# A change to a kernel

A Trainium2 kernel in raw Bass. Each change is traced through the code before it is run; then its result is given, and at the end why.

## The inputs

From the reference program:

~~~python
kernel_name = 'mk_adj_preln_d2_adj_256_a7e1ba'
~~~

The reference program's inputs, by name, type and shape:

~~~text
x: float32 [8, 2048, 256]
adj: int32 [2048, 2048]
L0_gnn_Wq: float32 [256, 256]
L0_gnn_bq: float32 [256]
L0_gnn_Wk: float32 [256, 256]
L0_gnn_bk: float32 [256]
L0_gnn_Wv: float32 [256, 256]
L0_gnn_bv: float32 [256]
L0_gnn_Wo: float32 [256, 256]
L0_gnn_bo: float32 [256]
L0_gnn_gamma: float32 [256]
L0_gnn_beta: float32 [256]
L1_gnn_W: float32 [256, 256]
L1_gnn_a: float32 [128]
~~~

## The kernel

This version passes the check below. Parts that the changes do not touch are left out, as marked.

~~~python
import math
import concourse.bass as bass
from concourse import mybir
from contextlib import ExitStack
ALU = mybir.AluOpType
ACT = mybir.ActivationFunctionType
AX_X = mybir.AxisListType.X
F32 = mybir.dt.float32
F16 = mybir.dt.float16
I32 = mybir.dt.int32
U8 = mybir.dt.uint8
RMAX = bass.bass_isa.ReduceOp.max
P = 128
IW = 512
CHUNK = 256
CLIP = 10.0
EPS = 1e-5
ALPHA = 0.2
BEHIND = 2
LAG = 2
EBUF = 8
# ... lines 22 to 28 stand in the diff
    D = F // 4
    PAIRS = F // (2 * D)
    IB = N // IW
# ... lines 32 to 37 stand in the diff
    G_B = G_QK + G_QK + G_V
    J_B = G_WO + G_TR
    T_IB, T_PR, T_B = NT, IB * NT, PAIRS * IB * NT
    C_IB, C_PR, C_B = NCH, IB * NCH, PAIRS * IB * NCH
    CUT_FIRST, CUT_OTHER = (set(), {1, 3, 5, 7, 9, 11, 13}), {3, 7, 11}
    ADD_FIRST, ADD_OTHER = ({NCH - 1}, {NCH - 1}), set(range(NCH)) - {1, 3, 5}
    assert all(NT - 1 not in s for s in (*CUT_FIRST, CUT_OTHER))
    assert all(NCH - 1 in s for s in (*ADD_FIRST, ADD_OTHER)) and BEHIND <= JC
# ... lines 46 to 54 left out
        before = ib * len(other) + len([t for t in other if t <= upto])
# ... lines 56 to 64 left out
    with ExitStack() as ctx_:
        def sb(name, shape, dt):
            return ctx_.enter_context(nc.sbuf_tensor(name, shape, dt))
        def sem(name):
            return ctx_.enter_context(nc.semaphore(name))
        mask = sb("a_mask", [P, NT, N], U8)
        h = sb("a_h", [P, NT, F], F32)
        xr = sb("a_xr", [P, NT, F], F32)
        o = sb("a_o", [P, NT, F], F32)
        hT = sb("a_hT", [P, KT, N], F32)
        v = sb("a_v", [P, NT, F], F32)
        ctxT = sb("a_ctxT", [P, PAIRS, N], F32)
        q_st = sb("a_q_st", [P, 2, N], F16)
        kh_st = sb("a_kh_st", [P, 2, N], F16)
        kl_st = sb("a_kl_st", [P, 2, N], F16)
        e = sb("a_e", [P, EBUF, 2, IW], F32)
        q_hi, q_lo, k_hi, k_lo = (e[:, EBUF // 2 + i, :, :].rearrange("p a n -> p (a n)").bitcast(F16)
                                  for i in range(4))
        wq, wk = sb("a_wq", [P, KT, F], F32), sb("a_wk", [P, KT, F], F32)
        wv, wo = sb("a_wv", [P, KT, F], F32), sb("a_wo", [P, KT, F], F32)
        bq_c, bk_c = sb("a_bq", [P, PAIRS], F32), sb("a_bk", [P, PAIRS], F32)
        bv_r, bo_r = sb("a_bv", [P, F], F32), sb("a_bo", [P, F], F32)
        gamma_r, beta_r = sb("a_gamma", [P, F], F32), sb("a_beta", [P, F], F32)
        both = sb("a_both", [P, 2, 2, IW], F32)
# ... lines 89 to 93 left out
        part = sb("a_part", [P, IW], F32)
        ident = sb("a_ident", [P, P], F32)
        ones = sb("a_ones", [P, D], F32)
        stats = sb("a_stats", [P, NT, 6], F32)
        mv = sb("a_mv", [P, NT, 2], F32)
        rstd_x, shift_x = sb("a_rstd_x", [P, NT], F32), sb("a_shift_x", [P, NT], F32)
        rstd_r, shift_r = sb("a_rstd_r", [P, NT], F32), sb("a_shift_r", [P, NT], F32)
        rstd_o = sb("a_rstd_o", [P, NT], F32)
        sc = ctx_.enter_context(nc.psum_tensor("a_sc", [P, 4, IW], F32))
        num = ctx_.enter_context(nc.psum_tensor("a_num", [P, 2, IW], F32))
        den = ctx_.enter_context(nc.psum_tensor("a_den", [P, IW], F32))
        pj = ctx_.enter_context(nc.psum_tensor("a_pj", [P, IW], F32))
# ... lines 106 to 111 stand in the diff
        x1_stored = sem("a_x1_stored")
        stats_made = sem("a_stats_made")
        waited = sem("a_waited")
        mv_ready = sem("a_mv_ready")
        pool_step = sem("a_pool_step")
        rstd_ready = sem("a_rstd_ready")
        shift_ready = sem("a_shift_ready")
# ... lines 119 to 141 left out
        ln_ready = sem("a_ln_ready")
        inverse_ready = sem("a_inverse_ready")
        chunk_free = sem("a_chunk_free")
        ctx_added = sem("a_ctx_added")
        ctx_done = sem("a_ctx_done")
        post_step = sem("a_post_step")
        out_ready = sem("a_out_ready")
# ... lines 149 to 154 stand in the diff
            return b * G_B + G_FIRST
        def g_qk_next(b):
            return b * G_B + G_FIRST + G_QK
        def g_v_next(b):
            return b * G_B + G_FIRST + G_QK + G_QK
        def j_wo(b):
            return b * J_B - G_WO
        def j_tr(b, first):
            return 0 if first else b * J_B
        @block.sync
        def _(sp):
            sp.dma_start(h[:], rows_of(x, 0)).then_inc(x_in, 16)
            for w, src in ((wq, wqT), (wk, wkT), (wv, wvT), (wo, woT)):
                sp.dma_start(w[:], src.rearrange("(k p) n -> p k n", p=P)).then_inc(weights_in, 16)
            for c, src in ((bq_c, bq), (bk_c, bk), (bv_c, bv_cols)):
# ... lines 170 to 179 stand in the diff
                    mine = slice(hd * D, (hd + 1) * D)
                    for dst, src in ((kh_st, k_hi), (kl_st, k_lo)):
                        sp.dma_start(dst[0:D, hd, :], src[mine, :]).then_inc(k_stacked, 16)
                        sp.dma_start(dst[D:P, hd, :], src[mine, :]).then_inc(k_stacked, 16)
                for cols, free, done in ((slice(0, IW), IB + 1, q_begun), (slice(IW, N), 2 * IB, q_stacked)):
                    sp.wait_ge(group_free, g + 4 + free)
                    for hd in range(2):
                        mine = slice(hd * D, (hd + 1) * D)
                        sp.dma_start(q_st[0:D, hd, cols], q_hi[mine, cols]).then_inc(done, 16)
                        sp.dma_start(q_st[D:P, hd, cols], q_lo[mine, cols]).then_inc(done, 16)
            def store(b):
                sp.wait_ge(out_ready, b + 1)
                sp.sem_inc(waited, 1)
                sp.dma_start(rows_of(x1, b), o[:]).then_inc(x1_stored, 16)
# ... lines 194 to 216 left out
        def _(pool):
            pool.memset(ident[:], 0.0).then_inc(pool_step, 1)
            pool.memset(ones[:], 1.0).then_inc(const_ready, 1)
# ... lines 220 to 226 left out
            def make_rstd(k, rstd):
                pool.wait_ge(mv_ready, k + 1)
                pool.sem_inc(waited, 1)
                nc.gpsimd.tensor_scalar(rstd[:], mv[:, :, 1], EPS, None, ALU.add).then_inc(pool_step, 1)
                pool.wait_ge(pool_step, k + 3)
                nc.gpsimd.tensor_tensor(rstd[:], rstd[:], half_neg.broadcast_to([P, NT]), ALU.pow).then_inc(rstd_ready, 1)
            def batch(b, first, nxt):
# ... lines 234 to 238 left out
                nc.gpsimd.tensor_tensor(o[:], o[:], spread(bo_r[:], NT), ALU.add).then_inc(bias_added, 1)
                nc.gpsimd.tensor_tensor(xr[:], xr[:], spread(beta_r[:], NT), ALU.add).then_inc(bias_added, 1)
# ... lines 241 to 247 left out
        def _(act):
            nc.scalar.preload_act_table_set("natural_log_exp_and_others")
            act.sem_inc(ln_ready, 1)
            def make_h(t):
                nc.scalar.activation(h[:, t, :], h[:, t, :], ACT.Relu, bias=shift_x[:, t:t + 1],
                                     scale=rstd_x[:, t:t + 1]).then_inc(h_ready, 1)
            def make_o(t):
                nc.scalar.activation(o[:, t, :], xr[:, t, :], ACT.Relu, bias=shift_r[:, t:t + 1],
                                     scale=rstd_r[:, t:t + 1]).then_inc(o_ready, 1)
            def high_halves(first, pr):
                for g in range(G_QK):
                    to, bias = ((k_hi, bk_c), (q_hi, bq_c))[g // IB]
                    act.wait_ge(group_ready, first + g + 1)
                    nc.scalar.activation(to[:, (g % IB) * IW:(g % IB + 1) * IW], sc[:, g % 4, :], ACT.Identity,
                                         bias=bias[:, pr:pr + 1]).then_inc(hi_ready, 1)
            def invert(done):
                act.wait_ge(den_made, done + 3)
                act.wait_ge(ctx_added, done + 1)
                nc.scalar.activation(part[:], den[:], ACT.Ln, bias=lo_sum).then_inc(ln_ready, 1)
                act.wait_ge(ln_ready, done + 2)
                nc.scalar.activation(part[:], part[:], ACT.Exp, scale=-1.0).then_inc(inverse_ready, 1)
# ... lines 269 to 272 left out
            def scale_v_sums(b):
                act.wait_ge(v_sum_ready, b + 1)
                for pr in range(PAIRS):
                    last = nc.scalar.activation(v_sum[:, pr, :], den[:, pr * NCH:(pr + 1) * NCH], ACT.Identity,
                                                bias=bv_lo[:, pr:pr + 1], scale=LO)
                last.then_inc(v_sum_made, 1)
            def attend(b, pr, nxt):
                t0, c0 = b * T_B + pr * T_PR, b * C_B + pr * C_PR
                def block_of(ib, first):
                    for jt in range(NT):
# ... lines 283 to 287 left out
                        nc.scalar.activation(e[:, jt % EBUF, :, :], sc[:, 2 * (jt % 2):2 * (jt % 2) + 2, :],
                                             ACT.Exp, scale=float(D) ** -0.5).then_inc(exp_ready, 1)
# ... lines 290 to 316 left out
                    high_halves(g_qk_next(b), 0)
                    scale_v_sums(b + 1)
            act.wait_ge(shift_ready, 1)
            for t in range(NT):
                make_h(t)
            act.wait_ge(weights_in, 176)
            high_halves(G_TR, 0)
# ... lines 324 to 330 stand in the diff
        @block.vector
        def _(dve):
            dve.sem_inc(group_free, 4)
            dve.sem_inc(chunk_free, 2)
            dve.sem_inc(ctx_added, 1)
            dve.sem_inc(behind_free, 1)
            def stats_of(src, t):
# ... lines 338 to 344 left out
            def make_shift(k):
                dve.wait_ge(rstd_ready, k + 1)
                nc.vector.scalar_tensor_tensor(shift_x[:], mv[:, :, 0], -1.0, rstd_x[:], ALU.mult,
                                               ALU.mult).then_inc(shift_ready, 1)
# ... lines 349 to 351 left out
            def move_hT(first):
                for g in range(G_TR):
                    dve.wait_ge(group_ready, first + g + 1)
                    nc.vector.tensor_copy(hT[:, g % KT, (g // KT) * IW:(g // KT + 1) * IW],
                                          sc[:, g % 4, :]).then_inc(group_free, 1)
            def low_half(first, g, pr, halves):
                hi, lo, bias = ((k_hi, k_lo, bk_c), (q_hi, q_lo, bq_c))[g // IB]
                cols = slice((g % IB) * IW, (g % IB + 1) * IW)
                dve.wait_ge(hi_ready, halves + g + 1)
                nc.vector.scalar_tensor_tensor(lo[:, cols], sc[:, g % 4, :], bias[:, pr:pr + 1],
                                               hi[:, cols], ALU.add, ALU.subtract).then_inc(group_free, 1)
            def move_v(first, g):
                dve.wait_ge(group_ready, first + g + 1)
                nc.vector.tensor_tensor(v[:, 2 * g:2 * g + 2, :], sc[:, g % 4, :].rearrange("p (a f) -> p a f", a=2),
                                        spread(bv_r[:], 2), ALU.add).then_inc(group_free, 1)
# ... lines 367 to 369 left out
            def weigh(b, pr, at, ib, jt):
# ... lines 371 to 377 left out
                nc.vector.scalar_tensor_tensor(slot, slot, HI - LO, spread(mask[:, jt, bass.ds(ib * IW, IW)], 2),
                                               ALU.min, ALU.mult).then_inc(p_ready, 1)
            def add_tiles(at, done, jt):
                dve.wait_ge(p_ready, at + 1)
                dve.wait_ge(den_made, done + 1)
                nc.vector.tensor_tensor(both[:, (jt // JC) % 2, :, :], e[:, (jt - 1) % EBUF, :, :], e[:, jt % EBUF, :, :],
                                        ALU.add).then_inc(both_ready, 1)
            def normalise(done, pr, c, cols, fresh):
                dve.wait_ge(p_used, EBUF + JC * (done + 1))
                dve.wait_ge(inverse_ready, done + 1)
                nc.vector.scalar_tensor_tensor(part[:], num[:, c % 2, :], v_sum[:, pr, c:c + 1],
                                               part[:], ALU.add, ALU.mult).then_inc(chunk_free, 1)
# ... lines 390 to 392 left out
                else:
                    nc.vector.tensor_tensor(cols, cols, part[:], ALU.add).then_inc(ctx_added, 1)
            def add_context(b, g, j):
                dve.wait_ge(behind_ready, j + 1)
                rows = o[:, 2 * g:2 * g + 2, :]
                nc.vector.tensor_tensor(rows, pj[:].rearrange("p (a f) -> p a f", a=2), rows,
                                        ALU.add).then_inc(behind_free, 1)
# ... lines 400 to 403 left out
            def move_hT_group(g, j):
                dve.wait_ge(behind_ready, j + 1)
                nc.vector.tensor_copy(hT[:, g % KT, (g // KT) * IW:(g // KT + 1) * IW], pj[:]).then_inc(behind_free, 1)
            def centre(t):
                nc.vector.scalar_tensor_tensor(o[:, t, :], o[:, t, :], mv[:, t, 0:1], gamma_r[:], ALU.subtract,
                                               ALU.mult).then_inc(post_step, 1)
            def finish(b, t):
                dve.wait_ge(post_step, b * NT + t + 1)
                return nc.vector.scalar_tensor_tensor(o[:, t, :], o[:, t, :], rstd_o[:, t:t + 1], xr[:, t, :],
                                                      ALU.mult, ALU.add)
            def attend(b, pr, first_b, nxt):
                t0, c0 = b * T_B + pr * T_PR, b * C_B + pr * C_PR
                end_last = pr == 0 and not first_b
                def block_of(ib, first, last):
                    for jt in range(NT):
                        if jt % JC == 0 and not (first and jt < LAG * JC):
                            c = jt // JC - LAG
                            cols = ctxT[:, pr, bass.ds((ib if c >= 0 else ib - 1) * IW, IW)]
# ... lines 422 to 459 left out
                for c in range(NCH - LAG, NCH):
                    normalise(c0 + C_PR - NCH + c, pr, c, ctxT[:, pr, N - IW:N], False)
# ... lines 462 to 491 left out
            dve.wait_ge(x_in, 16)
            for t in range(NT):
                stats_of(h, t)
            aggregate(0)
            make_shift(0)
            dve.wait_ge(shift_ready, 1)
            keep()
# ... lines 499 to 504 stand in the diff
                low_half(G_TR, g, 0, 0)
# ... lines 506 to 511 stand in the diff
            with dve.Fori(1, B - 1) as b:
                batch(b, False, True)
            batch(B - 1, False, False)
        @block.tensor
        def _(pe):
            pe.wait_ge(const_ready, 4)
            pe.sem_inc(p_used, EBUF)
# ... lines 519 to 521 left out
            def transpose_h(first, tiles):
                for g in range(G_TR):
                    group(first + g)
                    pe.wait_ge(h_ready, tiles + 4 * (g // KT) + 4)
# ... lines 526 to 530 left out
            def project_qk(first, pr, groups):
                for g in groups:
                    group(first + g)
                    w = (wk, wq)[g // IB]
                    for kt in range(KT):
                        last = nc.tensor.matmul(sc[:, g % 4, :], w[:, kt, pr * P:(pr + 1) * P],
                                                hT[:, kt, (g % IB) * IW:(g % IB + 1) * IW],
                                                start=(kt == 0), stop=(kt == KT - 1))
                    last.then_inc(group_ready, 1)
            def project_v(first):
                for g in range(G_V):
                    group(first + g)
                    for k in range(2):
                        t = 2 * g + k
                        for kt in range(KT):
                            last = nc.tensor.matmul(sc[:, g % 4, k * F:(k + 1) * F], hT[:, kt, t * P:(t + 1) * P],
                                                    wv[:, kt, :], start=(kt == 0), stop=(kt == KT - 1))
                    last.then_inc(group_ready, 1)
            def project_context(g, j):
                pe.wait_ge(behind_free, j + 1)
                for k in range(2):
                    t = 2 * g + k
                    for pr in range(PAIRS):
                        last = nc.tensor.matmul(pj[:, k * F:(k + 1) * F], ctxT[:, pr, t * P:(t + 1) * P],
                                                wo[:, pr, :], start=(pr == 0), stop=(pr == PAIRS - 1))
                last.then_inc(behind_ready, 1)
            def transpose_next(g, j):
                pe.wait_ge(behind_free, j + 1)
                for k in range(4):
                    last = nc.tensor.transpose(pj[:, k * P:(k + 1) * P],
                                               h[:, 4 * (g // KT) + k, (g % KT) * P:(g % KT + 1) * P], ident[:])
                last.then_inc(behind_ready, 1)
            def score(ib, jt):
                rows = slice(jt * P, (jt + 1) * P)
                for hd in range(2):
                    out = sc[:, 2 * (jt % 2) + hd, :]
                    q = q_st[:, hd, bass.ds(ib * IW, IW)]
                    nc.tensor.matmul(out, kh_st[:, hd, rows], q, start=True, stop=False)
                    last = nc.tensor.matmul(out, kl_st[:, hd, rows], q, start=False, stop=True)
                last.then_inc(scores_ready, 1)
            def sum_v(b):
                pe.wait_ge(h_summed, b + 1)
                for pr in range(PAIRS):
                    for kt in range(KT):
                        last = nc.tensor.matmul(den[:, pr * NCH:(pr + 1) * NCH], wv[:, kt, pr * P:(pr + 1) * P],
                                                h_sum[:, kt, :], start=(kt == 0), stop=(kt == KT - 1))
                last.then_inc(v_sum_ready, 1)
            def apply(at, done, jt, pr, inc):
# ... lines 579 to 582 left out
                for hd in range(2):
                    last = nc.tensor.matmul(num[hd * D:(hd + 1) * D, c, :],
                                            v[:, jt, pr * P + hd * D:pr * P + (hd + 1) * D],
# ... lines 586 to 588 left out
            def sum_added(done, c, added):
                pe.wait_ge(both_ready, added)
                pe.wait_ge(ln_ready, done + 1)
                for hd in range(2):
                    last = nc.tensor.matmul(den[hd * D:(hd + 1) * D, :], ones[:], both[:, c % 2, hd, :],
                                            start=True, stop=True)
                last.then_inc(den_made, 1)
            def sum_tiles(at, done, jt):
                pe.wait_ge(p_ready, at + 1)
                pe.wait_ge(ln_ready, done + 1)
                for k in range(JC):
                    for hd in range(2):
                        last = nc.tensor.matmul(den[hd * D:(hd + 1) * D, :], ones[:],
# ... lines 602 to 661 left out
            transpose_h(0, 0)
            pe.wait_ge(weights_in, 176)
            pe.wait_ge(group_free, G_TR + 4)
            project_qk(G_TR, 0, range(G_QK))
            project_v(G_TR + G_QK)
            sum_v(0)
            batch(0, True, True)
# ... lines 669 to 675 stand in the diff
    HW = 2 * IW
    FX = F + 2 * HEADS
    NH = KT * N // HW
    TB = NH * NT
    PB = 4
    TK = IW // P
# ... lines 682 to 687 stand in the diff
    for n in range(NH):
        for k in range(G_END):
            behind[n * NT + 2 + k].append(("end", n - 1, k))
    for i, t in enumerate((31, 32, 33, 37)):
        behind[t] += [("prep", 2 * i), ("prep", 2 * i + 1)]
    for i in range(G_PJ // 2):
        behind[38 + i] += [("prep", G_TR + 2 * i), ("prep", G_TR + 2 * i + 1)]
# ... lines 695 to 697 left out
    with ExitStack() as ctx_:
        def sb(name, shape, dt):
            return ctx_.enter_context(nc.sbuf_tensor(name, shape, dt))
        def sem(name):
            return ctx_.enter_context(nc.semaphore(name))
        mask = sb("b_mask", [P, NT, N], U8)
        hv = sb("b_hv", [P, NT, F], F32)
        u = sb("b_u", [P, NT, F], F32)
        hT = sb("b_hT", [P, KT, N], F32)
        sd = sb("b_sd", [P, NT, 2 * HEADS], F32)
        g32 = sb("b_g32", [P, NT, HEADS, 32], F32)
        r = sb("b_r", [P, HEADS, N], F32)
        p = sb("b_p", [P, PB, 2, HW], F32)
        xr = sb("b_xr", [P, 2, 2 * TK, P], F32)
        num_s = sb("b_num_s", [P, 2, 2, IW], F32)
        den_s = sb("b_den_s", [P, 2, IW], F32)
        y = sb("b_y", [P, 2 * TK, P], F32)
        neg = sb("b_neg", [P, 2 * TK, P], F32)
        wx = sb("b_wx", [P, KT, FX], F32)
# ... lines 717 to 726 stand in the diff
        q, q_next = sb("b_q", [P, HEADS, NT], F32), sb("b_q_next", [P, HEADS, NT], F32)
# ... lines 728 to 734 stand in the diff
        rstd, shift = sb("b_rstd", [P, NT], F32), sb("b_shift", [P, NT], F32)
        num = ctx_.enter_context(nc.psum_tensor("b_num", [P, 2, 2, IW], F32))
# ... lines 737 to 746 stand in the diff
        wx_ready = sem("b_wx_ready")
        x_in = sem("b_x_in")
        xr_in = [sem("b_xr_in0"), sem("b_xr_in1")]
        out_stored = [sem("b_out_stored0"), sem("b_out_stored1")]
        stats_made = sem("b_stats_made")
        waited = sem("b_waited")
        mv_ready = sem("b_mv_ready")
# ... lines 754 to 757 left out
        prep_free = sem("b_prep_free")
# ... lines 759 to 773 left out
        end_free = sem("b_end_free")
# ... lines 775 to 779 left out
        def groups_of(first, nxt):
            return [g for g in order if (nxt or g[0] == "end") and not (first and g[:2] == ("end", -1))]
        def bank_of(first, nxt):
            begin = G_PREP if first else G_PREP + len(groups_of(True, True))
            assert len(groups_of(False, True)) % 2 == 0
            return {g: (begin + i) % 2 for i, g in enumerate(groups_of(first, nxt))}
        def last_banks():
            used = G_PREP + len(groups_of(True, True)) + len(groups_of(False, False))
            return [(used + k) % 2 for k in range(G_END)]
        def batches(eng, batch):
            batch(0, True, True)
# ... lines 791 to 800 stand in the diff
            rows = dram[bass.ds(b, 1), (n % 2) * HW:(n % 2 + 1) * HW, (n // 2) * P:(n // 2 + 1) * P]
            return rows.rearrange("a (t p) f -> p (a t) f", p=P)
        @block.sync
        def _(sp):
# ... lines 805 to 814 stand in the diff
                sp.dma_start(s_dram, s_rows[:]).then_inc(s_out, 16)
                sp.wait_ge(s_out, 16 * b + 16)
                sp.sem_inc(waited, 1)
            def spread_s(b, heads):
                for hd in heads:
                    row = s_dram[hd * NT:(hd + 1) * NT, :].rearrange("(a t) p -> a (t p)", a=1)
                    sp.dma_start(r[:, hd, :], row.broadcast_to([P, N])).then_inc(s_in[hd], 16)
            def load_part(b, n, first):
# ... lines 823 to 825 left out
                sp.dma_start(xr[:, n % 2, :, :], part_of(x1, b, n)).then_inc(xr_in[n % 2], 16)
# ... lines 827 to 830 left out
            def batch(b, first, nxt):
# ... lines 832 to 836 left out
                if nxt:
                    sp.wait_ge(u_ready[1], b + 1)
                    sp.sem_inc(waited, 1)
                    sp.dma_start(hv[:], rows_of(x1, b + 1)).then_inc(x_in, 16)
# ... lines 841 to 863 left out
        def _(pool):
            pool.memset(ident[:], 0.0).then_inc(pool_step, 1)
            pool.memset(half_neg[:], -0.5).then_inc(pool_step, 1)
            pool.memset(ones[:], 1.0).then_inc(const_ready, 1)
# ... lines 868 to 871 left out
            with pool.Fori(0, B) as b:
                pool.wait_ge(mv_ready, b + 1)
                pool.sem_inc(waited, 1)
                nc.gpsimd.tensor_scalar(var_eps[:], mv[:, :, 1], EPS, None, ALU.add).then_inc(pool_step, 1)
# ... lines 876 to 881 left out
        def _(act):
            nc.scalar.preload_act_table_set("natural_log_exp_and_others")
            def make_h(b):
                act.wait_ge(shift_ready, b + 1)
                for t in range(NT):
                    nc.scalar.activation(hv[:, t, :], hv[:, t, :], ACT.Relu, bias=shift[:, t:t + 1],
                                         scale=rstd[:, t:t + 1]).then_inc(h_ready, 1)
            def move_group(b, k, bank):
                act.wait_ge(prep_ready, b * G_PREP + k + 1)
                if k < G_TR:
                    nc.scalar.activation(hT[:, k % KT, (k // KT) * IW:(k // KT + 1) * IW], pj[:, bank, :],
                                         ACT.Copy).then_inc(prep_free, 1)
                elif k < G_TR + G_PJ:
                    nc.scalar.activation(hv[:, k - G_TR, :], pj[:, bank, 0:F], ACT.Copy)
                    nc.scalar.activation(sd[:, k - G_TR, :], pj[:, bank, F:FX], ACT.Copy).then_inc(prep_free, 1)
# ... lines 897 to 903 stand in the diff
                    d = sd[:, :, HEADS + hd]
                    nc.scalar.activation(g[:, hd, :], d, ACT.Exp, bias=top_g[:, hd:hd + 1], scale=ALPHA)
                    last = nc.scalar.activation(q_next[:, hd, :], d, ACT.Exp, bias=top_q[:, hd:hd + 1],
                                                scale=1.0 - ALPHA)
                last.then_inc(gq_ready, 1)
            def make_r(b, heads):
                for hd in heads:
# ... lines 911 to 913 left out
                    nc.scalar.activation(r[:, hd, :], r[:, hd, :], ACT.Exp, scale=ALPHA - 1.0).then_inc(r_ready, 1)
            def copy_sums(b, n):
                act.wait_ge(p_used, PB + (b * NH + n + 1) * NT)
                nc.scalar.activation(den_s[:, n % 2, :], den[:, n % 2, :], ACT.Copy).then_inc(sums_copied, 1)
                nc.scalar.activation(num_s[:, n % 2, :, :], num[:, n % 2, :, :], ACT.Copy).then_inc(sums_copied, 1)
# ... lines 919 to 949 left out
            for k in range(G_PREP):
# ... lines 951 to 957 left out
        def _(dve):
            def stats_of(t):
                nc.vector.bn_stats(stats[:, t, :], hv[:, t, :]).then_inc(stats_made, 1)
# ... lines 961 to 966 left out
            def make_shift(b):
                dve.wait_ge(rstd_ready, b + 1)
                nc.vector.scalar_tensor_tensor(shift[:], mv[:, :, 0], -1.0, rstd[:], ALU.mult,
                                               ALU.mult).then_inc(shift_ready, 1)
            def take_s(b):
                dve.wait_ge(prep_free, b * G_PREP + G_TR + G_PJ)
# ... lines 973 to 975 left out
            def scale_top(b):
                dve.wait_ge(top_ready, b + 1)
                nc.vector.tensor_scalar(top_g[:], top[:], -ALPHA, None, ALU.mult)
                nc.vector.tensor_scalar(top_q[:], top[:], ALPHA - 1.0, None, ALU.mult).then_inc(tops_scaled, 1)
            def make_u(b, hd):
                dve.wait_ge(gq_ready, b + 1)
                cols = slice(hd * D, (hd + 1) * D)
                gain = g[:, hd, :].rearrange("p (t z) -> p t z", z=1)
                nc.vector.tensor_tensor(u[:, :, cols], hv[:, :, cols], gain.broadcast_to([P, NT, D]), ALU.mult)
                last = nc.vector.tensor_copy(g32[:, :, hd, :], gain.broadcast_to([P, NT, 32]))
                if hd % 2:
                    last.then_inc(u_ready[hd // 2], 1)
            def weigh(b, n, jt):
                dve.wait_ge(p_used, b * TB + n * NT + jt + 1)
                cols = slice((n % 2) * HW, (n % 2 + 1) * HW)
                for k in range(2):
                    hd = 2 * (n // 2) + k
                    last = nc.vector.scalar_tensor_tensor(p[:, jt % PB, k, :], r[:, hd, cols], q[:, hd, jt:jt + 1],
                                                          mask[:, jt, cols], ALU.max, ALU.mult)
# ... lines 995 to 1004 stand in the diff
                    nc.vector.tensor_tensor(y[:, ib * TK:(ib + 1) * TK, :].rearrange("p k (a d) -> p k a d", a=2),
# ... lines 1006 to 1011 stand in the diff
                dve.wait_ge(neg_exp, m + 1)
                nc.vector.scalar_tensor_tensor(y[:], y[:], 0.0, neg[:], ALU.max, ALU.add).then_inc(elu_step, 1)
                dve.wait_ge(xr_in[n % 2], 16 * (2 * b + n // 2) + 16)
                dve.wait_ge(elu_step, m + 1)
                part = xr[:, n % 2, :, :]
                nc.vector.scalar_tensor_tensor(part, y[:], -1.0, part, ALU.add, ALU.add).then_inc(out_ready, 1)
            def batch(b, first, nxt):
# ... lines 1019 to 1023 left out
                for n in range(NH):
                    if n % 2 == 0:
                        dve.wait_ge(r_ready, b * HEADS + n + 2)
                    for jt in range(NT):
                        weigh(b, n, jt)
                        i = n * NT + jt
                        if i in (4, 5):
                            make_u(b, i - 2)
                        if jt == 6 and not (first and n == 0):
                            bb, nn = (b, n - 1) if n else (b - 1, 3)
# ... lines 1034 to 1039 stand in the diff
                                    dve.wait_ge(x_in, 16 * b + 32)
                                stats_of(i - 10)
                            if i == 26:
                                aggregate(b + 1)
                            if i == 28:
                                make_shift(b + 1)
                            if i == 49:
                                take_s(b + 1)
# ... lines 1048 to 1058 left out
            for kt in range(KT):
                for part in range(2):
                    if n:
                        dve.wait_ge(wa_step, 2 * n)
                    nc.vector.tensor_tensor(wa[:], wx[:, kt, 0:F].rearrange("p (h d) -> p h d", h=HEADS),
                                            spread(a_r[:, part * D:(part + 1) * D], HEADS), ALU.mult).then_inc(wa_step, 1)
                    dve.wait_ge(wa_step, 2 * n + 1)
                    nc.vector.reduce_sum(wx[:, kt, F + part * HEADS:F + (part + 1) * HEADS], wa[:],
                                         axis=AX_X).then_inc(wa_step, 1)
                    n += 1
            dve.wait_ge(wa_step, 2 * n)
# ... lines 1070 to 1085 stand in the diff
            finish_sums(B - 1, 3, last_banks())
            finish_elu(B - 1, 3)
        @block.tensor
        def _(pe):
            def prepare(b, k, bank):
                if k < G_TR:
                    pe.wait_ge(h_ready, b * NT + 4 * (k // KT) + 4)
                    for i in range(4):
                        t = 4 * (k // KT) + i
                        last = nc.tensor.transpose(pj[:, bank, i * P:(i + 1) * P],
                                                   hv[:, t, (k % KT) * P:(k % KT + 1) * P], ident[:])
                elif k < G_TR + G_PJ:
                    t = k - G_TR
                    if t == 0:
                        pe.wait_ge(prep_free, b * G_PREP + G_TR)
                    for kt in range(KT):
                        last = nc.tensor.matmul(pj[:, bank, 0:FX], hT[:, kt, t * P:(t + 1) * P], wx[:, kt, :],
                                                start=(kt == 0), stop=(kt == KT - 1))
                elif k == ROWS:
                    pe.wait_ge(s_c_ready, b + 1)
                    pe.sem_inc(waited, 1)
                    last = nc.tensor.transpose(pj[0:HEADS * NT, bank, 0:P], s_c[:].rearrange("p h t -> p (h t)"),
# ... lines 1108 to 1114 stand in the diff
                pe.wait_ge(sums_copied, 2 * (b * NH + n) + min(k, 1) + 1)
                src = den_s[:, n % 2, :] if k == 0 else num_s[:, n % 2, k - 1, :]
                for i in range(TK):
                    last = nc.tensor.transpose(pj[:, bank, i * P:(i + 1) * P], src[:, i * P:(i + 1) * P], ident[:])
                last.then_inc(end_ready, 1)
            def released(b, group):
                if group[0] == "prep":
                    return prep_free, (b + 1) * G_PREP + group[1] + 1
                return end_free, (b * NH + group[1]) * G_END + group[2] + 1
            def batch(b, first, nxt):
                groups, at = groups_of(first, nxt), bank_of(first, nxt)
                if first:
                    before = [(prep_free, ROWS + 1), (prep_free, MEAN + 1)]
                else:
                    before = [released(b - 1, g_) for g_ in order[-2:]]
                frees = before + [released(b, g_) for g_ in groups]
                done = 0
# ... lines 1132 to 1156 stand in the diff
                        for ib in range(2):
# ... lines 1158 to 1170 stand in the diff
                                continue
                            pe.wait_ge(*frees[done])
                            done += 1
                            if g_[0] == "prep":
                                prepare(b + 1, g_[1], at[g_])
                            else:
                                bb, nn = (b, g_[1]) if g_[1] >= 0 else (b - 1, 3)
                                finish(bb, nn, g_[2], at[g_])
            pe.wait_ge(const_ready, 3)
            for k in range(G_TR):
                if k >= 2:
# ... lines 1182 to 1188 stand in the diff
                last.then_inc(mask_h_used, 1)
                if t == 0:
                    pe.wait_ge(wx_ready, 1)
                pe.wait_ge(prep_free, G_TR + t - 1)
                prepare(0, G_TR + t, (G_TR + t) % 2)
            for k in (ROWS, MEAN):
# ... lines 1195 to 1200 stand in the diff
                if k == 0:
                    pe.wait_ge(end_free, (B * NH - 1) * G_END)
                if k == 2:
                    pe.wait_ge(end_free, (B * NH - 1) * G_END + 1)
                finish(B - 1, 3, k, last_banks()[k])
def kernel(**inputs):
    import numpy as _np
    import concourse.bacc as _bacc
    from concourse import mybir as _mybir
# ... lines 1210 to 1212 left out
    def put(name, a):
        a = _np.ascontiguousarray(a)
        arrays[name] = a
        return nc.dram_tensor(name, a.shape, _mybir.dt.from_np(a.dtype), kind="ExternalInput").ap()
    x = _np.asarray(inputs["x"])
    B, N, F = x.shape
    f32 = _mybir.dt.float32
    x_d = put("x", x)
    adjT = put("adjT", _np.asarray(inputs["adj"]).T)
    wT = {k: put(f"w{k}T", _np.asarray(inputs[f"L0_gnn_W{k}"]).T) for k in "qkvo"}
    bc = {k: put(f"b{k}_cols", _np.asarray(inputs[f"L0_gnn_b{k}"]).reshape(F // P, P).T) for k in "qkv"}
    br = {k: put(f"b{k}", inputs[f"L0_gnn_b{k}"]) for k in "vo"}
# ... lines 1225 to 1233 stand in the diff
~~~

## The check

Each version is built for the chip and then run in the instruction-level simulator with its race detector on. The run must end, and the outputs must be finite and agree with the reference within bounds. A version can fail by a data race, a semaphore race, a deadlock, NaN or inf, wrong values, a read of memory that it has not written, or a refusal by the build. The simulator fills memory that was never written with NaN and refuses most reads of bytes that still belong to an earlier tile.

## Change 1, to the kernel above

~~~diff
--- before.py
+++ after.py
@@ -22,7 +22,7 @@
 def spread(ap, n):
     p, m = ap.shape
     return ap.rearrange("p (a m) -> p a m", a=1).broadcast_to([p, n, m])
-def layer0(nc, x, adjT, wqT, bq, wkT, bk, wvT, bv, bv_cols, woT, bo, gamma, beta, x1):
+def layer0(nc, x, adjT, wqT, bq, wkT, bk, wvT, bv, bv_cols, woT, bo, gamma, beta, near, x1):
     B, N, F = x.shape
     NT = N // P
     KT = F // P
@@ -32,6 +32,7 @@
     NCH = N // CHUNK
     JC = CHUNK // P
     assert PAIRS == KT == 2 and 2 * D == P and JC == 2 and NT % EBUF == 0
+    NEAR = NT // 2
     LO, HI = math.exp(-CLIP), math.exp(CLIP)
     G_TR, G_V, G_QK, G_WO = KT * NT // 4, NT // 2, 2 * IB, NT // 2
     G_FIRST = G_TR + G_QK + G_V
@@ -106,6 +107,7 @@
         weights_in = sem("a_weights_in")
         adj_in = [sem("a_adj_in0"), sem("a_adj_in1")]
         mask_built = sem("a_mask_built")
+        near_stored = [sem(f"a_near_stored{k}") for k in range(NEAR)]
         const_ready = sem("a_const_ready")
         x_in = sem("a_x_in")
         xr_in = sem("a_xr_in")
@@ -149,6 +151,8 @@
         block = ctx_.enter_context(nc.Block())
         def stage(t):
             return e[:, 2 * (t % 2):2 * (t % 2) + 2, :, :].rearrange("p a b n -> p (a b n)").bitcast(I32)
+        def near_tile(t):
+            return v[:, (t % NEAR) * 2:(t % NEAR) * 2 + 2, :].rearrange("p a f -> p (a f)").bitcast(U8)[:, 0:N]
         def rows_of(dram, b):
             return dram[bass.ds(b, 1), :, :].rearrange("a (t p) f -> p (a t) f", p=P)
         def g_qk1(b):
@@ -170,10 +174,15 @@
                 sp.dma_start(c[:], src).then_inc(weights_in, 16)
             for r, src in ((bv_r, bv), (bo_r, bo), (gamma_r, gamma), (beta_r, beta)):
                 sp.dma_start(r[:], src.rearrange("(a n) -> a n", a=1).broadcast_to([P, F])).then_inc(weights_in, 16)
+            def store_near(t):
+                sp.wait_ge(mask_built, 2 * (t + 1))
+                sp.dma_start(near[t * P:(t + 1) * P, :], near_tile(t)).then_inc(near_stored[t % NEAR], 16)
             for t in range(NT):
                 if t >= 2:
-                    sp.wait_ge(mask_built, t - 1)
+                    store_near(t - 2)
                 sp.dma_start(stage(t), adjT[t * P:(t + 1) * P, :]).then_inc(adj_in[t % 2], 16)
+            store_near(NT - 2)
+            store_near(NT - 1)
             def stack(g):
                 sp.wait_ge(group_free, g + 4 + IB)
                 for hd in range(2):
@@ -324,7 +333,7 @@
             act.wait_ge(const_ready, 4)
             act.wait_ge(bv_scaled, 1)
             scale_v_sums(0)
-            act.wait_ge(mask_built, NT)
+            act.wait_ge(mask_built, 2 * NT)
             with act.Fori(0, B - 1) as b:
                 batch(b, True)
             batch(B - 1, False)
@@ -499,6 +508,9 @@
             for t in range(NT):
                 dve.wait_ge(adj_in[t % 2], 16 * (t // 2 + 1))
                 nc.vector.tensor_scalar(mask[:, t, :], stage(t), 0.0, None, ALU.not_equal).then_inc(mask_built, 1)
+                if t >= NEAR:
+                    dve.wait_ge(near_stored[t % NEAR], 16)
+                nc.vector.tensor_scalar(near_tile(t), stage(t), 0.0, None, ALU.is_gt).then_inc(mask_built, 1)
             dve.wait_ge(weights_in, 176)
             move_hT(0)
             for g in range(G_QK):
@@ -506,6 +518,8 @@
             nc.vector.tensor_scalar(bv_lo[:], bv_c[:], CHUNK * LO, None, ALU.mult).then_inc(bv_scaled, 1)
             dve.wait_ge(group_free, G_TR + 4)
             sum_h()
+            for k in range(NEAR):
+                dve.wait_ge(near_stored[k], 32)
             for g in range(G_V):
                 move_v(G_TR + G_QK, g)
             batch(0, True, True)
@@ -669,7 +683,7 @@
             with pe.Fori(1, B - 1) as b:
                 batch(b, False, True)
             batch(B - 1, False, False)
-def layer1(nc, x1, adjT, w, a, s_dram, out):
+def layer1(nc, x1, near, w, a, s_dram, out):
     B, N, F = x1.shape
     NT, KT, D = N // P, F // P, F // 4
     HEADS = F // D
@@ -682,6 +696,7 @@
     G_TR, G_PJ = KT * NT // 4, NT
     G_PREP = G_TR + G_PJ + 2
     G_END = 3
+    M_IN = 4
     ROWS, MEAN = G_PREP - 2, G_PREP - 1
     assert NH == 4 and KT == 2 and NT == 16
     behind = {t: [] for t in range(TB)}
@@ -717,10 +732,11 @@
         a_r = sb("b_a", [P, 2 * D], F32)
         wa = sb("b_wa", [P, HEADS, D], F32)
         ident = sb("b_ident", [P, P], F32)
-        ones = sb("b_ones", [P, 32], F32)
+        ones = sb("b_ones", [P, P], F32)
         ones_h = sb("b_ones_h", [P, 1], F16)
         lone = sb("b_lone", [1, N], F32)
-        mean_v = sb("b_mean_v", [1, F], F32)
+        lone_c = sb("b_lone_c", [P, NT], F32)
+        mean_v, mean_next = sb("b_mean_v", [P, F], F32), sb("b_mean_next", [P, F], F32)
         s_c = sb("b_s_c", [P, HEADS, NT], F32)
         s_rows = sb("b_s_rows", [HEADS * NT, P], F32)
         g = sb("b_g", [P, HEADS, NT], F32)
@@ -728,7 +744,7 @@
         dmax = sb("b_dmax", [P, HEADS], F32)
         top = sb("b_top", [P, HEADS], F32)
         top_g, top_q = sb("b_top_g", [P, HEADS], F32), sb("b_top_q", [P, HEADS], F32)
-        rz = sb("b_rz", [P, TK, 2, 2], F32)
+        rz, den_c = sb("b_rz", [P, TK, 2, 2], F32), sb("b_den_c", [P, TK, 2, 2], F32)
         stats = sb("b_stats", [P, NT, 6], F32)
         mv = sb("b_mv", [P, NT, 2], F32)
         var_eps, half_neg = sb("b_var", [P, NT], F32), sb("b_half", [P, NT], F32)
@@ -737,10 +753,15 @@
         den = ctx_.enter_context(nc.psum_tensor("b_den", [P, 2, IW], F32))
         pj = ctx_.enter_context(nc.psum_tensor("b_pj", [P, 2, IW], F32))
         weights_in = sem("b_weights_in")
-        adj_in = [sem("b_adj_in0"), sem("b_adj_in1")]
+        mask_in = [sem(f"b_mask_in{k}") for k in range(M_IN)]
         mask_built = sem("b_mask_built")
         mask_h_used = sem("b_mask_h_used")
         lone_ready = sem("b_lone_ready")
+        lone_turned = sem("b_lone_turned")
+        lone_kept = sem("b_lone_kept")
+        den_ready = sem("b_den_ready")
+        y_step = sem("b_y_step")
+        mean_kept = sem("b_mean_kept")
         const_ready = sem("b_const_ready")
         pool_step = sem("b_pool_step")
         wa_step = sem("b_wa_step")
@@ -791,10 +812,8 @@
             with eng.Fori(1, B - 1) as b:
                 batch(b, False, True)
             batch(B - 1, False, False)
-        def stage(t):
-            return p[:, t % 2, :, :].rearrange("p a n -> p (a n)").bitcast(I32)
         def stage_h(t):
-            return p[:, 2 + t % 2, 0, :].bitcast(F16)
+            return p[:, t % PB, 0, :].bitcast(F16)
         def rows_of(dram, b):
             return dram[bass.ds(b, 1), :, :].rearrange("a (t p) f -> p (a t) f", p=P)
         def part_of(dram, b, n):
@@ -805,10 +824,9 @@
             sp.dma_start(hv[:], rows_of(x1, 0)).then_inc(x_in, 16)
             sp.dma_start(wx[:, :, 0:F], w.rearrange("(k p) n -> p k n", p=P)).then_inc(weights_in, 16)
             sp.dma_start(a_r[:], a.rearrange("(a n) -> a n", a=1).broadcast_to([P, 2 * D])).then_inc(weights_in, 16)
-            for t in range(NT):
-                if t >= 2:
-                    sp.wait_ge(mask_built, 2 * (t - 1))
-                sp.dma_start(stage(t), adjT[t * P:(t + 1) * P, :]).then_inc(adj_in[t % 2], 16)
+            for k in range(M_IN):
+                tiles = slice(k * NT // M_IN, (k + 1) * NT // M_IN)
+                sp.dma_start(mask[:, tiles, :], near.rearrange("(t p) n -> p t n", p=P)[:, tiles, :]).then_inc(mask_in[k], 16)
             def rows_out(b):
                 sp.wait_ge(prep_free, b * G_PREP + ROWS + 1)
                 sp.sem_inc(waited, 1)
@@ -897,7 +915,7 @@
                 elif k == ROWS:
                     nc.scalar.activation(s_rows[:], pj[0:HEADS * NT, bank, 0:P], ACT.Copy).then_inc(prep_free, 1)
                 else:
-                    nc.scalar.activation(mean_v[:], pj[0:1, bank, 0:F], ACT.Copy, scale=1.0 / N).then_inc(prep_free, 1)
+                    nc.scalar.activation(mean_next[:], pj[:, bank, 0:F], ACT.Copy, scale=1.0 / N).then_inc(prep_free, 1)
             def make_gq(b):
                 act.wait_ge(tops_scaled, b + 1)
                 for hd in range(HEADS):
@@ -995,10 +1013,16 @@
                 last.then_inc(p_ready, 1)
             def finish_sums(b, n, banks):
                 m = b * NH + n
+                if n == 0:
+                    dve.wait_ge(mean_kept, b + 1)
+                alone = lone_c[:, (n % 2) * 2 * TK:(n % 2 + 1) * 2 * TK]
                 dve.wait_ge(end_ready, m * G_END + 1)
-                sums = pj[:, banks[0], :].rearrange("p (k c z) -> p k c z", k=TK, c=4)[:, :, :, 0]
-                nc.vector.reciprocal(rz[:].rearrange("p k a c -> p k (a c)"), sums).then_inc(end_free, 1)
+                sums = pj[:, banks[0], :].rearrange("p (k a i z) -> p k a i z", k=TK, a=2, i=2)[:, :, :, :, 0]
+                nc.vector.tensor_tensor(den_c[:], sums, alone.rearrange("p (z i k) -> p k z i", z=1, i=2)
+                                        .broadcast_to([P, TK, 2, 2]), ALU.add).then_inc(end_free, 1)
                 dve.wait_ge(end_free, m * G_END + 1)
+                nc.vector.reciprocal(rz[:], den_c[:]).then_inc(den_ready, 1)
+                dve.wait_ge(den_ready, m + 1)
                 for ib in range(2):
                     dve.wait_ge(end_ready, m * G_END + 2 + ib)
                     scale = rz[:, :, :, ib].rearrange("p k (a z) -> p k a z", z=1).broadcast_to([P, TK, 2, D])
@@ -1006,6 +1030,11 @@
                                             pj[:, banks[1 + ib], :].rearrange("p (k a d) -> p k a d", k=TK, a=2),
                                             scale, ALU.mult).then_inc(end_free, 1)
                 dve.wait_ge(end_free, (m + 1) * G_END)
+                for t in range(2 * TK):
+                    last = nc.vector.scalar_tensor_tensor(y[:, t, :], mean_v[:, (n // 2) * P:(n // 2 + 1) * P],
+                                                          alone[:, t:t + 1], y[:, t, :], ALU.mult, ALU.add)
+                last.then_inc(y_step, 1)
+                dve.wait_ge(y_step, m + 1)
                 nc.vector.tensor_scalar(neg[:], y[:], 0.0, None, ALU.min).then_inc(neg_ready, 1)
             def finish_elu(b, n):
                 m = b * NH + n
@@ -1034,6 +1063,9 @@
                             finish_sums(bb, nn, [at[("end", n - 1, k)] for k in range(G_END)])
                         if jt == 9 and not (first and n == 0):
                             finish_elu(*((b, n - 1) if n else (b - 1, 3)))
+                        if i == 10:
+                            dve.wait_ge(prep_free, (b + 1) * G_PREP)
+                            nc.vector.tensor_copy(mean_v[:], mean_next[:]).then_inc(mean_kept, 1)
                         if nxt:
                             if 10 <= i < 10 + NT:
                                 if i == 10:
@@ -1070,16 +1102,17 @@
             dve.sem_inc(wx_ready, 1)
             dve.wait_ge(const_ready, 2)
             for t in range(NT):
-                dve.wait_ge(adj_in[t % 2], 16 * (t // 2 + 1))
-                nc.vector.tensor_scalar(mask[:, t, :], stage(t), 0.0, None, ALU.is_gt).then_inc(mask_built, 1)
-                if t >= 2:
-                    dve.wait_ge(mask_h_used, t - 1)
-                nc.vector.tensor_scalar(stage_h(t), stage(t), 0.0, None, ALU.is_gt).then_inc(mask_built, 1)
+                dve.wait_ge(mask_in[t * M_IN // NT], 16)
+                if t >= PB:
+                    dve.wait_ge(mask_h_used, t - PB + 1)
+                nc.vector.tensor_copy(stage_h(t), mask[:, t, :]).then_inc(mask_built, 1)
             dve.wait_ge(mask_h_used, NT)
             nc.vector.tensor_scalar(lone[:], num[0:1, :, :, :].rearrange("p a b n -> p (a b n)"), 0.0, None,
                                     ALU.is_equal).then_inc(lone_ready, 1)
             take_s(0)
             scale_top(0)
+            dve.wait_ge(lone_turned, 1)
+            nc.vector.tensor_copy(lone_c[:], num[:, 0, 0, 0:NT]).then_inc(lone_kept, 1)
             make_u(0, 0)
             make_u(0, 1)
             batches(dve, batch)
@@ -1108,7 +1141,7 @@
                                                ident[:])
                 else:
                     for t in range(NT):
-                        last = nc.tensor.matmul(pj[0:1, bank, 0:F], ones[:, 0:1], hv[:, t, :],
+                        last = nc.tensor.matmul(pj[:, bank, 0:F], ones[:], hv[:, t, :],
                                                 start=(t == 0), stop=(t == NT - 1))
                 last.then_inc(prep_ready, 1)
             def finish(b, n, k, bank):
@@ -1132,25 +1165,10 @@
                 for n in range(NH):
                     s, pr = n % 2, n // 2
                     m = b * NH + n
-                    rows = (n % 2) * HW
                     if not (first and n < 2):
                         pe.wait_ge(sums_copied, 2 * (m - 1))
                     if n % 2 == 0:
-                        if n == 0:
-                            pe.wait_ge(prep_free, (b + 1) * G_PREP)
                         pe.wait_ge(u_ready[pr], b + 1)
-                    for ib in range(2):
-                        alone = lone[0:1, rows + ib * IW:rows + (ib + 1) * IW]
-                        for k in range(2):
-                            nc.tensor.matmul(num[k * D:(k + 1) * D, s, ib, :],
-                                             mean_v[0:1, pr * P + k * D:pr * P + (k + 1) * D], alone,
-                                             start=True, stop=False)
-                    for ib in range(2):
-                        alone = lone[0:1, rows + ib * IW:rows + (ib + 1) * IW]
-                        for k in range(2):
-                            c = 2 * k + ib
-                            nc.tensor.matmul(den[c * 32:(c + 1) * 32, s, :], ones[0:1, :], alone,
-                                             start=True, stop=False)
                     for jt in range(NT):
                         end = jt == NT - 1
                         pe.wait_ge(p_ready, b * TB + n * NT + jt + 1)
@@ -1158,13 +1176,13 @@
                             for k in range(2):
                                 nc.tensor.matmul(num[k * D:(k + 1) * D, s, ib, :],
                                                  u[:, jt, pr * P + k * D:pr * P + (k + 1) * D],
-                                                 p[:, jt % PB, k, ib * IW:(ib + 1) * IW], start=False, stop=end)
+                                                 p[:, jt % PB, k, ib * IW:(ib + 1) * IW], start=(jt == 0), stop=end)
                         for ib in range(2):
                             for k in range(2):
                                 c = 2 * k + ib
                                 last = nc.tensor.matmul(den[c * 32:(c + 1) * 32, s, :], g32[:, jt, 2 * pr + k, :],
                                                         p[:, jt % PB, k, ib * IW:(ib + 1) * IW],
-                                                        start=False, stop=end)
+                                                        start=(jt == 0), stop=end)
                         last.then_inc(p_used, 1)
                         for g_ in behind[n * NT + jt]:
                             if g_ not in at:
@@ -1182,7 +1200,7 @@
                     pe.wait_ge(prep_free, k - 1)
                 prepare(0, k, k % 2)
             for t in range(NT):
-                pe.wait_ge(mask_built, 2 * t + 2)
+                pe.wait_ge(mask_built, t + 1)
                 for k in range(N // IW):
                     last = nc.tensor.matmul(num[0:1, k // 2, k % 2, :], ones_h[:], stage_h(t)[:, k * IW:(k + 1) * IW],
                                             start=(t == 0), stop=(t == NT - 1))
@@ -1195,6 +1213,11 @@
                 pe.wait_ge(prep_free, k - 1)
                 prepare(0, k, k % 2)
             pe.wait_ge(lone_ready, 1)
+            for t in range(NT):
+                last = nc.tensor.matmul(num[:, 0, 0, t:t + 1], lone[0:1, t * P:(t + 1) * P], ones[0:1, 0:1],
+                                        start=True, stop=True)
+            last.then_inc(lone_turned, 1)
+            pe.wait_ge(lone_kept, 1)
             pe.sem_inc(p_used, PB)
             batches(pe, batch)
             for k in range(G_END):
@@ -1225,9 +1248,10 @@
     gamma, beta = put("gamma", inputs["L0_gnn_gamma"]), put("beta", inputs["L0_gnn_beta"])
     w1, a1 = put("w1", inputs["L1_gnn_W"]), put("a1", inputs["L1_gnn_a"])
     x1 = nc.dram_tensor("x1", (B, N, F), f32, kind="Internal").ap()
+    near = nc.dram_tensor("near", (N, N), _mybir.dt.uint8, kind="Internal").ap()
     s_rows = nc.dram_tensor("s_rows", (4 * N // P, P), f32, kind="Internal").ap()
     out = nc.dram_tensor("out", (B, N, F), f32, kind="ExternalOutput").ap()
-    layer0(nc, x_d, adjT, wT["q"], bc["q"], wT["k"], bc["k"], wT["v"], br["v"], bc["v"], wT["o"], br["o"], gamma, beta, x1)
-    layer1(nc, x1, adjT, w1, a1, s_rows, out)
+    layer0(nc, x_d, adjT, wT["q"], bc["q"], wT["k"], bc["k"], wT["v"], br["v"], bc["v"], wT["o"], br["o"], gamma, beta, near, x1)
+    layer1(nc, x1, near, w1, a1, s_rows, out)
     r = _run(nc, [arrays], core_ids=[0])
     return r.results[0]["out"]
~~~

### Trace

1. Hunks in order.
- layer0 takes `near`; `NEAR = NT // 2`; eight `near_stored` semaphores; `near_tile(t)` views two rows of `v` as U8.
- SP: `store_near`, and load t now gated by mask_built 2*(t-1). ACT: gate 2*NT. DVE: a second op per tile, and waits of 32 before `move_v`.
- layer1: `M_IN`; buffers `ones` [P,P], `lone_c`, `mean_v`/`mean_next` [P,F], `den_c`; new semaphores; `stage` gone, `stage_h` uses all PB slots; mask loaded by DMA.
- ACT writes `mean_next` on all partitions. `finish_sums` adds `alone` and `mean_v` on DVE; copy to `mean_v` at i == 10.
- PE: MEAN over 128 rows; lone matmuls and one prep_free wait removed, `start=(jt == 0)`; 16 K=1 matmuls turn `lone` into columns. Host: `near` in DRAM.

2. Shapes. layer1 asserts NT == 16, so N = 2048; KT = 2, so F = 256. A pair of `v` rows is 2*256*4 = 2048 bytes, exactly N U8 elements. Eight pairs fill 16 rows: in bounds, no overlap.

3. Does the layer0 staging hold? Tile t: DVE's not_equal brings mask_built to 2t+1, is_gt to 2t+2. SP at t=2 runs `store_near(0)`, waits 2, stores, then loads tile 2 into stage 0; both reads of tile 0 are done. Middle, t=8: DVE waits near_stored[0] >= 16, from `store_near(0)` issued at SP's t=2, so no cycle. Last: `store_near(15)` waits 32, which DVE reaches after near_stored[7] >= 16. Second stores on a semaphore are issued only after DVE has passed the first wait, so 16 has one meaning. The full count means the data has landed, as the Trainium skill's DMA page states, and each slot has its own semaphore, which is what that page's warning asks.

4. Who else touches `v` and `e`? `move_v` follows the waits for 32 on all eight, so every store has read its bytes. PE reads `v` after it is filled. `stage` is e[0..3]; `high_halves` and `low_half` use e[4..7]. ACT's exp into e[0..3] follows `mask_built, 2 * NT`: total 32, reached at t=15.

5. Is `near` in DRAM before layer1 reads it? DVE has seen all 32s inside layer0, hence before the block ends. layer1 reallocates SBUF and reads `x1` across the same boundary; the boundary's own code is not printed. The stores are complete on DVE's side before it.

6. Mask in layer1. Each of four DMAs fills four tiles with its own semaphore; `mask_in[t * M_IN // NT]` maps t=0..3 to 0, 15 to 3. `stage_h(t)` is 1024 fp32 = 2048 fp16. t=4 waits mask_h_used 1 (tile 0 consumed), t=15 waits 12 (tile 11, same slot 3). PE waits t+1. No cycle: PE's prepares between those tiles need hT, wx and ACT, not later mask tiles.

7. Turning `lone`. PE does ROWS and MEAN before `lone_ready`. DVE sends lone_ready, then `take_s`, which feeds ROWS through s_c_ready, then `scale_top`, then waits lone_turned. Nothing PE needs before it increments lone_turned lies behind DVE's wait for it. Operands: lone[0:1,128] stationary, ones[0:1,0:1] moving, output [128,1] in fp32. Each matmul has start=True, which clears bits and not data, so the earlier columns stay. Matmuls finish in order, so the last increment covers all 16. num[0:1] was read by DVE before lone_ready: no overwrite too soon. All 16 columns × 128 partitions are written before the copy to `lone_c`; PE waits lone_kept before reusing num.

8. DVE never waits lone_kept itself: could `lone_c` be stale in `finish_sums`? PE passes lone_kept before any batch matmul, and `dve.wait_ge(end_ready, m * G_END + 1)` follows PE's later work, so the order comes through PE.

9. Accumulation with start at jt == 0. Each (s, ib) of num is one bank; k=0 writes partitions 0-63, k=1 64-127: separate quadrants. den's c takes one quadrant each. Thus no start clears another open group. The first matmul overwrites stale contents. Reuse of s waits sums_copied 2*(m-1), which is the copy of m-2.

10. The removed `prep_free` wait on PE: what did it protect? mean_v for PE, now unused there. pj banks are still guarded by `frees`. hv: SP overwrites after u_ready[1] (i = 5); by then weigh(4) has waited p_used b*TB+5, meaning PE's tile 0, which is after the MEAN matmul in PE order. Still ordered.

11. mean buffers. DVE at i = 10 waits prep_free (b+1)*G_PREP, MEAN's move for batch b (MEAN is index G_PREP-1). Could this wait hang? PE formerly needed that value before tile 0, when DVE could be no further than four tiles ahead; hence it never depended on DVE reaching i = 10. Overwrite of `mean_next` for batch b+1: needs h of b+1, and ACT's `make_h` waits shift_ready, made by DVE at i = 28, after the copy. On `mean_v`, `finish_sums(b-1, 3)` runs at i = 6 and ends with a y_step wait, before the copy; (b,0) runs at i = 22 and waits mean_kept b+1. Values match for b = 0, middle and last.

12. `finish_sums` indexing. pj after transposes holds column k*128 + c*32 + z with c = 2a + ib, so "(k a i z)" with z = 32 is right. `alone` has tile index i*4 + k, rearranged to [P,4,1,2] and broadcast to [P,4,2,2]. Only one operand is in PSUM; three free dims, as the y product has. The counts: end_free still gains 3 per m; den_ready and y_step gain 1 each, waited at m+1.

13. Values. Old: (num + alone*mean)/(den + alone). A row with alone = 1 has num = den = 0, so new y = 0*1 + mean. Otherwise alone = 0 and y = num/den. Column slice (n//2)*P matches the head pair; y's t = ib*4 + k matches alone's t. MEAN with ones[P,P] gives the full sum on every partition, scaled 1/N. `ones` is memset whole and PE waits const_ready 3.

14. Space. layer1's printed buffers total near 202,400 bytes; growth is about 1.5 KiB. The usable figure is about 208 KiB = 212,992, so some 10 KB remain.

15. Weighing: no fault appears in the printed lines. The riskiest access is ACT's next write of `mean_next` against the DVE copy, closed by `act.wait_ge(shift_ready, b + 1)`; next is `v` as staging, closed by `dve.wait_ge(near_stored[k], 32)`. Residual doubt lies in ACT's unprinted batch order and the block boundary. The forecast is a pass.

Verdict before the run: it passes the check (chance of passing: 85 in 100).

### Result

The version passed the check.

## Why change 1 passed

A near version failed with a semaphore race:

~~~text
SemaphoreRace: DVE (I-11376) waits for semaphore $147 b_mask_in >= 16, which can be met by SP (I-10588) (incremented it to 16) and also by SP (I-10591) (incremented it to 64): on hardware the wait may pass after either.
~~~

From that version to this one:

~~~diff
--- before.py
+++ after.py
@@ -108,5 +108,5 @@
         adj_in = [sem("a_adj_in0"), sem("a_adj_in1")]
         mask_built = sem("a_mask_built")
-        near_stored = sem("a_near_stored")
+        near_stored = [sem(f"a_near_stored{k}") for k in range(NEAR)]
         const_ready = sem("a_const_ready")
         x_in = sem("a_x_in")
@@ -177,5 +177,5 @@
             def store_near(t):
                 sp.wait_ge(mask_built, 2 * (t + 1))
-                sp.dma_start(near[t * P:(t + 1) * P, :], near_tile(t)).then_inc(near_stored, 16)
+                sp.dma_start(near[t * P:(t + 1) * P, :], near_tile(t)).then_inc(near_stored[t % NEAR], 16)
             for t in range(NT):
                 if t >= 2:
@@ -510,5 +510,5 @@
                 nc.vector.tensor_scalar(mask[:, t, :], stage(t), 0.0, None, ALU.not_equal).then_inc(mask_built, 1)
                 if t >= NEAR:
-                    dve.wait_ge(near_stored, 16 * (t - NEAR + 1))
+                    dve.wait_ge(near_stored[t % NEAR], 16)
                 nc.vector.tensor_scalar(near_tile(t), stage(t), 0.0, None, ALU.is_gt).then_inc(mask_built, 1)
             dve.wait_ge(weights_in, 176)
@@ -519,5 +519,6 @@
             dve.wait_ge(group_free, G_TR + 4)
             sum_h()
-            dve.wait_ge(near_stored, 16 * NT)
+            for k in range(NEAR):
+                dve.wait_ge(near_stored[k], 32)
             for g in range(G_V):
                 move_v(G_TR + G_QK, g)
@@ -753,5 +754,5 @@
         pj = ctx_.enter_context(nc.psum_tensor("b_pj", [P, 2, IW], F32))
         weights_in = sem("b_weights_in")
-        mask_in = sem("b_mask_in")
+        mask_in = [sem(f"b_mask_in{k}") for k in range(M_IN)]
         mask_built = sem("b_mask_built")
         mask_h_used = sem("b_mask_h_used")
@@ -826,5 +827,5 @@
             for k in range(M_IN):
                 tiles = slice(k * NT // M_IN, (k + 1) * NT // M_IN)
-                sp.dma_start(mask[:, tiles, :], near.rearrange("(t p) n -> p t n", p=P)[:, tiles, :]).then_inc(mask_in, 16)
+                sp.dma_start(mask[:, tiles, :], near.rearrange("(t p) n -> p t n", p=P)[:, tiles, :]).then_inc(mask_in[k], 16)
             def rows_out(b):
                 sp.wait_ge(prep_free, b * G_PREP + ROWS + 1)
@@ -1102,5 +1103,5 @@
             dve.wait_ge(const_ready, 2)
             for t in range(NT):
-                dve.wait_ge(mask_in, 16 * (t * M_IN // NT + 1))
+                dve.wait_ge(mask_in[t * M_IN // NT], 16)
                 if t >= PB:
                     dve.wait_ge(mask_h_used, t - PB + 1)
~~~

The easiest place to break was the counting of several DMAs in flight. In the passing version the four mask loads run on SP with no wait between them, and `dve.wait_ge(mask_in[t * M_IN // NT], 16)` names one load's own semaphore, so 16 can come only from that load.

The near version put all four on one `b_mask_in`. Its message says the wait for 16 "can be met by SP (I-10588)" and also by I-10591, which "incremented it to 64": four increments of 16 on one semaphore, so a later load's could let DVE read mask tiles of the first load that had not landed.

The rule is on the Trainium skill's DMA page, and the message agrees with it: a DMA's semaphore is counted up by up to 16 engines finishing independently, and when two DMAs in flight share one, a wait that counts only some of their increments can pass before the DMA it is meant for has landed.

`near_stored` was shared there too. There DVE waited for `16 * (t - NEAR + 1)`; the message does not name that wait, which DVE passes before the one it names. Now a slot's second store waits for `mask_built` of at least 18, after DVE has passed the slot's wait for 16, so 16 and 32 each have one meaning.

On a chip. No chip run of this version is shown, and a pass in the simulator leaves that open.

The trace in hindsight. The forecast was right. Step 6 decided it: each of the four mask loads has its own semaphore. Recounted and standing: `mask_built` 2t+2, total 32; `mask_h_used` 12 at t=15; copies 2*(m-1); columns k*128 + c*32 + z; growth 1,536 bytes. Step 7's `s_c_ready` increment, step 5's block boundary and step 15's ACT order rested on left-out lines; the simulator's pass settles those three doubts in the simulator only. Step 15 named `mean_next` as the riskiest access, while the near version broke at the mask loads that step 6 had closed.

To carry over. When a change starts several DMAs with no wait between them, check that each wait's count can come only from the DMAs it names: for example one semaphore per in-flight slot, with a slot's second DMA issued only after the first count has been waited for or reached.
